# A change to a kernel

A Trainium2 kernel in raw Bass. Each change is traced through the code before it is run; then its result is given, and at the end why.

## The inputs

The reference program's inputs, by name, type and shape:

~~~text
L0_attn_x: float32 [4, 1024, 128]
L0_attn_ln_gamma: float32 [128]
L0_attn_ln_beta: float32 [128]
L0_attn_w_qkv: float32 [128, 384]
L0_attn_b_qkv: float32 [384]
L0_attn_w_out: float32 [128, 128]
L0_attn_b_out: float32 [128]
L0_ffn_Wg_s: float32 [256, 128]
L0_ffn_Wu_s: float32 [256, 128]
L0_ffn_Wd_s: float32 [128, 256]
L0_ffn_Wg: float32 [8, 256, 128]
L0_ffn_Wu: float32 [8, 256, 128]
L0_ffn_Wd: float32 [8, 128, 256]
L0_ffn_Wr: float32 [8, 128]
L0_ffn_rb: float32 [8]
L1_attn_Wq: float32 [2048, 128]
L1_attn_Wk: float32 [2048, 128]
L1_attn_Wv: float32 [2048, 128]
L1_attn_Wo: float32 [128, 2048]
L1_attn_lambda_q1: float32 [8, 128]
L1_attn_lambda_k1: float32 [8, 128]
L1_attn_lambda_q2: float32 [8, 128]
L1_attn_lambda_k2: float32 [8, 128]
L1_attn_rms_scale: float32 [256]
L1_ffn_w_gate: float32 [352, 128]
L1_ffn_w_up: float32 [352, 128]
L1_ffn_w_down: float32 [128, 352]
~~~

## The kernel

This version passes the check below. Parts that the changes do not touch are left out, as marked.

~~~python
import math
from contextlib import ExitStack
import numpy as np
import concourse.bass as bass
from concourse import mybir
F32 = mybir.dt.float32
F32R = mybir.dt.float32r
BF16 = mybir.dt.bfloat16
ALU = mybir.AluOpType
ACT = mybir.ActivationFunctionType
X = mybir.AxisListType.X
P = 128
EPS = 1e-5
BANK = 512
ds = bass.ds
def stepper(engine, semaphore, base=0):
# ... lines 17 to 24 left out
    engine.nop(nofuse=True)
def sbuf(nc, ctx, name, shape, dt=F32):
    return ctx.enter_context(nc.sbuf_tensor(name, shape, dt))
class Core:
    def __init__(self, nc, ctx, dram):
        self.nc, self.ctx, self.dram = nc, ctx, dram
        self.B, self.T, self.C = dram["x"].shape
        self.tiles = self.B * self.T // P
# ... lines 33 to 40 left out
        self.ps = ctx.enter_context(nc.psum_tensor("ps", [P, 8, BANK], F32))
# ... lines 42 to 44 left out
def semaphore(core, name):
    return core.ctx.enter_context(core.nc.semaphore(name))
class Norm:
    def __init__(self, core, ctx, name, n, groups=1):
        self.core, self.n = core, n
# ... lines 50 to 56 left out
def norm_moments(norm, dve, rows, use, group=0):
# ... lines 58 to 64 left out
def norm_rstd(norm, pool, use, group=0):
# ... lines 66 to 69 left out
    pool.tensor_tensor(norm.rstd[:, columns], norm.rstd[:, columns], norm.core.minus_half[:, 0:norm.n],
                       ALU.pow).then_inc(norm.inverse, 1)
# ... lines 72 to 80 left out
HEAD = 8
GROUP = 4
PARTS = 3
SCORE_PRODUCTS = ((0, 0), (1, 0), (2, 0), (0, 1), (1, 1), (0, 2))
STACK_HALF = 64
class Stacks:
    RING = 3
    LOADS = 2 * (PARTS + len(SCORE_PRODUCTS))
    def __init__(self, core, ctx, q_parts_dram, k_parts_dram, router):
        sb = lambda name, shape, dt=F32: sbuf(core.nc, ctx, name, shape, dt)
        self.k = sb("k_stacks", [P, self.RING, 2, core.T], BF16)
        self.q = sb("q_stacks", [P, self.RING, 2, core.T], BF16)
        self.v1 = sb("v_and_one", [P, self.RING, core.per_batch, GROUP, 32])
        pairs = GROUP * core.per_batch
        self.mx_half, self.mx = sb("maxima_of_halves", [P, 2, 2, 2, pairs // 2, 1]), sb("maxima", [P, pairs])
        self.neg_rest, self.neg_parts = sb("neg_max_rest", [pairs, P]), sb("neg_max_parts", [pairs, PARTS, P], BF16)
# ... lines 97 to 102 left out
        self.stored, self.third_part = semaphore(core, "qk_parts_stored"), semaphore(core, "qk_third_part")
        self.loaded = [semaphore(core, f"stack_loaded{r}") for r in range(self.RING)]
    def store(self, queue, b):
        heads = slice(b * GROUP * 4, (b + 1) * GROUP * 4)
        for which, dst in ((0, self.q_parts), (1, self.k_parts)):
            queue.wait_ge(self.third_part, 2 * b + which + 1)
            for part in range(PARTS):
                out = dst[part, heads] if which == 0 else dst[heads, part]
                queue.dma_start(out, self.parts[:, which, b, part, :]).then_inc(self.stored, 16)
    def load(self, queue, u, r, side):
        heads = ds(u * GROUP + 2 * side, 2)
        base = STACK_HALF * side
        row = base
        for n in range(PARTS, 0, -1):
            queue.dma_start(self.k[row:row + n * HEAD, r, :, :], self.kd[0:n * HEAD, heads]).then_inc(self.loaded[r], 16)
            row += n * HEAD
        for n, (_, part) in enumerate(SCORE_PRODUCTS):
            row = base + n * HEAD
            queue.dma_start(self.q[row:row + HEAD, r, :, :], self.qd[part, :, heads]).then_inc(self.loaded[r], 16)
def qkv_phase(core, v_units, o_units, stacks, padded_weights):
    nc, d, ps, PB, B = core.nc, core.dram, core.ps, core.per_batch, core.B
    C, T = core.C, core.T
    ONES = float(np.array([0x3F803F80], np.uint32).view(np.float32)[0])
    HT, QK, V = 0, 2, 6
    with ExitStack() as ctx:
        sb = lambda name, shape, dt=F32: sbuf(core.nc, ctx, name, shape, dt)
# ... lines 129 to 131 left out
        bv, bo = sb("b_v_rows", [P, C]), stacks.bo
        x_norm, u_norm = Norm(core, ctx, "x_norm", PB, B), Norm(core, ctx, "u_norm", PB, B)
        shift = sb("u_norm_shift", [P, B, PB])
        u, hn = stacks.u, v_units.rearrange("p u t c -> p (u t c)").rearrange("p (b t c) -> p b t c", b=B, c=C)
        hT = sb("hT", [P, 2, T])
        full = o_units.rearrange("p t u c -> p (t u c)").rearrange("p (w r t) -> p w r t", w=2, r=2)
        parts = stacks.parts = sb("qk_parts", [P, 2, B, PARTS, T], BF16)
        x_in = [semaphore(core, f"x_in{b}") for b in range(B)]
# ... lines 140 to 147 left out
        rest_made, third_part = semaphore(core, "qk_rest_made"), stacks.third_part
# ... lines 149 to 155 left out
        with nc.Block() as block:
            @block.sync
            def _(sp):
                rows = d["x"].rearrange("b (t p) c -> p b t c", p=P)
                for b in range(B):
# ... lines 161 to 163 left out
                stacks.store(sp, 0)
                sp.wait_ge(stacks.stored, 16 * 2 * PARTS)
                sp.wait_ge(stack_ones, 2 * stacks.RING)
                for side in range(2):
                    stacks.load(sp, 0, 0, side)
            @block.vector
            def _(dve):
# ... lines 171 to 191 left out
                def take_v(b):
                    dve.wait_ge(v_psum, b + 1)
                    v_rows = v_units[:, b * GROUP:(b + 1) * GROUP, :, :].rearrange("p g t c -> p t g c")
                    nc.vector.tensor_tensor(v_rows, ps[:, V:V + 2, :].rearrange("p k (t g c) -> p (k t) g c", g=GROUP, c=32),
                                            bv[:].rearrange("p (o g c) -> p o g c", o=1, g=GROUP).to_broadcast([P, PB, GROUP, 32]),
# ... lines 197 to 211 left out
                for b in range(B):
# ... lines 213 to 217 left out
            def _(pool):
# ... lines 219 to 224 left out
                pool.memset(stacks.v1[:], 0.0).then_inc(v1_zeroed, 1)
# ... lines 226 to 235 left out
                for b in range(B):
                    u_rstd(b)
                    if b + 2 < B:
                        norm_rstd(x_norm, pool, b + 2, b + 2)
                    if b == 0:
                        pool.wait_ge(v1_zeroed, 1)
                        pool.memset(stacks.v1[:, :, :, :, HEAD:HEAD + 1], 1.0).then_inc(v1_ones, 1)
                        pool.wait_ge(v1_ones, 1)
                        for r in range(stacks.RING):
                            for side in range(2):
                                row = STACK_HALF * side + 32
                                pool.memset(stacks.k[row:row + 32, r].bitcast(F32), ONES).then_inc(stack_ones, 1)
                                pool.wait_ge(stack_ones, 2 * r + side + 1)
            @block.scalar
            def _(act):
# ... lines 251 to 282 left out
                for b in range(B):
                    take_full(b)
                    if b + 1 < B:
                        take_hT(b + 1)
                    if b + 2 < B:
# ... lines 288 to 290 left out
            def _(pe):
# ... lines 292 to 302 left out
                for b in range(B):
                    pe.wait_ge(hT_ready, b + 1)
                    for which in range(2):
                        if b:
                            pe.wait_ge(qk_full, 2 * (b - 1) + which + 1)
                        for half in range(T // BANK):
                            ins = nc.tensor.matmul(ps[:, QK + 2 * which + half, :], w[:, which * C:(which + 1) * C],
                                                   hT[:, b % 2, half * BANK:(half + 1) * BANK], start=True, stop=True)
                        ins.then_inc(qk_psum, 1)
                    if b + 1 < B:
# ... lines 313 to 319 left out
def attention_phase(core, v_units, o_units, stacks, fp4_weights, router, expert_weights, later):
    nc, ps, PB, T = core.nc, core.ps, core.per_batch, core.T
    UNITS = core.B * 4
    RING = stacks.RING
    HALF = STACK_HALF
    NAT_ROWS = HEAD * len(SCORE_PRODUCTS)
    ROWS = NAT_ROWS + PARTS
    SCALE = 1.0 / math.sqrt(HEAD)
    HALVES = T // BANK
    QT = BANK // P
    PAIRS = GROUP * PB
    STEPS = HALVES * PB
    PT = 4
    S_RING, NAT, NAT_BUFS, PV = 3, 3, 2, 7
    ORDER = (0, 2, 1, 3)
    LAG = 2
    LOADS = stacks.LOADS
    EARLY = 7
    SPLIT = STEPS - 4
    cut = [EARLY + (PAIRS - EARLY) * k // SPLIT for k in range(SPLIT + 1)]
    jobs_at = [range(cut[k], cut[k + 1]) for k in range(SPLIT)] + [range(0, 1), range(1, 3), range(3, 5), range(5, EARLY)]
    def sequence(u):
        order = []
        for k in range(STEPS):
            if u + (1 if k < SPLIT else 2) < UNITS:
                order += [("max", j) for j in jobs_at[k]]
            if k == SPLIT and u + 1 < UNITS:
                order.append(("shift", 0))
            if k == LAG and u:
                order.append(("o", 1))
            if k == PB + LAG:
                order.append(("o", 0))
        return order
    first = [("max", j) for j in range(PAIRS)] + [("early", 0), ("shift", 0)] + [("early", j) for j in range(1, EARLY)]
    taken = {(-1, job): n for n, job in enumerate(first)}
    for u in range(UNITS):
# ... lines 356 to 361 stand in the diff
        sb = lambda name, shape, dt=F32: sbuf(core.nc, ctx, name, shape, dt)
        kst, qst, v1, loaded = stacks.k, stacks.q, stacks.v1, stacks.loaded
# ... lines 364 to 369 stand in the diff
        u_added = semaphore(core, "x_plus_u")
        shift_in = [semaphore(core, f"shift_loaded{r}") for r in range(RING)]
        nat_psum, nat_max = semaphore(core, "scores_by_query"), semaphore(core, "nat_free")
        mx_ready, shift = semaphore(core, "maxima_ready"), semaphore(core, "shift_steps")
# ... lines 374 to 380 stand in the diff
        last_turn = taken[UNITS - 2, ("shift", 0)]
        def units(engine, unit):
            for u in range(UNITS):
                unit(u, u // RING, u % RING, u % 2)
        def ahead(turn, r, n):
            return turn + (r + n) // RING, (r + n) % RING
        def exists(u):
            return u < UNITS
        def starts(u):
            return u == 0
        def rows_of(h):
            return HALF * (h // 2), h % 2
        def send_shift(sp, u, r):
            sp.wait_ge(shift, (u + 1) * PARTS)
            for part in range(PARTS):
                for side in range(2):
                    row = HALF * side + NAT_ROWS + part
                    sp.dma_start(qst[row:row + 1, r, :, :].rearrange("p h (t q) -> p (h t) q", q=P),
                                 neg_parts[side * PAIRS // 2:(side + 1) * PAIRS // 2, part, :]).then_inc(shift_in[r], 16)
        with nc.Block() as block:
            @block.sync
            def _(sp):
                for b in range(1, core.B):
                    stacks.store(sp, b)
                    if b < RING:
                        for side in range(2):
                            stacks.load(sp, b, b, side)
                sp.wait_ge(stacks.stored, 16 * 2 * PARTS * core.B)
                send_shift(sp, 0, 0)
                send_shift(sp, 1, 1)
                prefetch(sp, later)
                def unit(u, turn, r, odd):
                    if exists(u + 2) and not starts(u):
                        sp.wait_ge(s_psum, u * STEPS * GROUP)
                        for side in range(2):
                            stacks.load(sp, u + 2, (r + 2) % RING, side)
                    if exists(u + 1):
                        send_shift(sp, u + 1, (r + 1) % RING)
                for u in range(1, UNITS):
                    unit(u, u // RING, u % RING, u % 2)
            @block.gpsimd
            def _(pool):
                def copy_v(u):
                    if u >= RING:
                        pool.wait_ge(pv, (u - RING + 1) * STEPS + PV0)
                    pool.tensor_copy(v1[:, u % RING, :, :, 0:HEAD], v_units[:, u, :, :].rearrange(
# ... lines 427 to 436 stand in the diff
                pool.tensor_tensor(core.x[:], core.x[:], stacks.bo[:].rearrange("p (o c) -> p o c", o=1).to_broadcast(
                    [P, core.tiles, core.C]), ALU.add).then_inc(u_added, 1)
# ... lines 439 to 445 stand in the diff
                    if c < router.POOL_ROWS:
# ... lines 447 to 453 stand in the diff
                    taken_by(turn)
                    p, t, half = j // (2 * PB), j // 2 % PB, j % 2
                    bank = NAT + 2 * buf
# ... lines 457 to 463 stand in the diff
                    taken_by(turn)
                    if sent is not None:
                        dve.wait_ge(*sent)
                    m = ps[0:PAIRS, NAT + 2 * buf, 0:P]
                    nc.vector.tensor_scalar(neg_parts[:, 0, :], m, -1.0, None, ALU.mult).then_inc(shift, 1)
                    dve.wait_ge(shift, u * PARTS + 1)
# ... lines 470 to 480 stand in the diff
                def unit(u, turn, r, odd):
                    for k in range(STEPS):
                        if k == SPLIT and exists(u + 1):
                            join_halves(odd ^ 1, turn_of(u, odd, ("max", PAIRS - 1))[0])
                        if exists(u + (1 if k < SPLIT else 2)):
                            for j in jobs_at[k]:
# ... lines 487 to 495 stand in the diff
                            if c == 0:
                                dve.wait_ge(u_added, 2)
                            router.wait_oT(dve, c)
                            nc.vector.tensor_copy(router.oT[:, c % 2, :], ps[:, CHUNK_OT, :]).then_inc(router.oT_ready, 1)
                            router.add(dve, c, CHUNK_OUT)
                            if c == router.FRONT - 1:
                                dve.wait_ge(fp4_weights.arrived, 16 * len(fp4_weights.loads))
                                fp4_round(dve, fp4_rounder, stepper(dve, fp4_rounded), fp4_weights.w[:], fp4_weights.w[:])
                for j in range(PAIRS):
                    maximum(0, j, *turn_of(-1, 0, ("max", j)))
                join_halves(0, turn_of(-1, 0, ("max", PAIRS - 1))[0])
                maximum(1, 0, *turn_of(-1, 0, ("early", 0)))
                split_maxima(0, None, *turn_of(-1, 0, ("shift", 0)))
                for j in range(1, EARLY):
                    maximum(1, j, *turn_of(-1, 0, ("early", j)))
                units(dve, unit)
                divide_o(UNITS - 1, 1, *turn_of(UNITS, 0, ("o", 1)))
            @block.scalar
            def _(act):
                act.sem_inc(s_free, S0)
                def take_o(u, half, before):
                    act.wait_ge(pv, u * STEPS + (half + 1) * PB + PV0)
# ... lines 518 to 523 stand in the diff
                            before = (u - 1, odd ^ 1, ("o", 0))
                            take_o(u - 1, 1, turn_of(*before)[0])
                        if k == PB + LAG:
                            take_o(u, 0, None if starts(u) else turn_of(u, odd, ("o", 1))[0])
                        act.wait_ge(pv, u * STEPS + k + 1)
                        for i, h in enumerate(ORDER):
# ... lines 530 to 542 stand in the diff
                    for side in range(2):
                        rows = slice(HALF * side, HALF * side + NAT_ROWS)
                        ins = nc.tensor.matmul(ps[:, NAT + 2 * buf + side, :], qst[rows, r, p, t * P:(t + 1) * P],
                                               kst[rows, r, p, half * BANK:(half + 1) * BANK], start=True, stop=True)
                    ins.then_inc(nat_psum, 1)
                def transpose_maxima(u, turn, buf):
                    free_turn(turn)
                    pe.wait_ge(mx_ready, u + 1)
                    nc.tensor.transpose(ps[0:PAIRS, NAT + 2 * buf, 0:P], mx[:], core.ident[:]).then_inc(nat_psum, 1)
                def products_with_v(u, r, k, first=True, second=True):
                    half, kb = divmod(k, PB)
                    if first:
                        pe.wait_ge(s_free, u * STEPS * GROUP + (k + 1) * GROUP + S0)
                        if k == 0:
                            pe.wait_ge(v_ready, u + 1)
                        if kb == 0 and not (starts(u) and half == 0):
                            pe.wait_ge(oT_out, 2 * u + half)
                    queries = slice(0 if first else BANK // 2, BANK if second else BANK // 2)
                    for h in range(GROUP):
                        ins = nc.tensor.matmul(ps[32 * h:32 * h + 32, PV, queries], v1[:, r, kb, h, :], probs[:, k % PT, h, queries],
# ... lines 563 to 565 left out
                def transpose_o(u, half, turn, buf):
                    free_turn(turn)
                    pe.wait_ge(oT_out, 2 * u + half + 1)
                    for t in range(QT):
                        ins = nc.tensor.transpose(ps[:, NAT + 2 * buf, t * P:(t + 1) * P], oT[:, t * P:(t + 1) * P], core.ident[:])
                    ins.then_inc(nat_psum, 1)
                def unit(u, turn, r, odd):
                    pe.wait_ge(shift_in[r], 16 * 2 * PARTS * (turn + 1))
                    for k in range(STEPS):
                        half, kb = divmod(k, PB)
                        n = 1 if k < SPLIT else 2
                        jobs = list(jobs_at[k]) if exists(u + n) else []
                        if k == SPLIT and exists(u + 2):
                            next_turn, next_r = ahead(turn, r, 2)
                            pe.wait_ge(loaded[next_r], 16 * LOADS * (next_turn + 1))
                        late = k % PB == LAG
                        for i, h in enumerate(ORDER):
                            pe.wait_ge(s_free, u * STEPS * GROUP + k * GROUP + i + 1)
                            base, p = rows_of(h)
                            rows = slice(base, base + ROWS)
                            nc.tensor.matmul(ps[:, (r + k + i) % S_RING, :], kst[rows, r, p, kb * P:(kb + 1) * P],
                                             qst[rows, r, p, half * BANK:(half + 1) * BANK],
                                             start=True, stop=True).then_inc(s_psum, 1)
                            if i != 1:
                                for j in jobs[i // 2:i // 2 + 1] if i < 3 else jobs[2:]:
                                    scores_by_query((r + n) % RING, j, *turn_of(u, odd, ("max", j)))
                            if late:
                                part = (i == 3, False)
                            else:
                                part = (i == 1, i == 3)
                            if k % PB == LAG + 1 and i == 0:
                                products_with_v(u, r, k - 1 - LAG, False, True)
                            if any(part):
                                if k >= LAG:
                                    products_with_v(u, r, k - LAG, *part)
                                elif not starts(u):
                                    products_with_v(u - 1, (r - 1) % RING, STEPS + k - LAG, *part)
                        if k == SPLIT and exists(u + 1):
                            transpose_maxima(u + 1, *turn_of(u, odd, ("shift", 0)))
                        if k == LAG and not starts(u):
                            transpose_o(u - 1, 1, *turn_of(u, odd, ("o", 1)))
                        if k == PB + LAG:
# ... lines 608 to 614 stand in the diff
                            router.project_o(pe, chunk_out[k], expert_weights.w_out, CHUNK_OUT, chunk_out[k] > 0)
                pe.wait_ge(loaded[0], 16 * LOADS)
                for j in range(PAIRS):
                    scores_by_query(0, j, *turn_of(-1, 0, ("max", j)))
                pe.wait_ge(loaded[1], 16 * LOADS)
                scores_by_query(1, 0, *turn_of(-1, 0, ("early", 0)))
                transpose_maxima(0, *turn_of(-1, 0, ("shift", 0)))
                for j in range(1, EARLY):
                    scores_by_query(1, j, *turn_of(-1, 0, ("early", j)))
                units(pe, unit)
                for k in range(STEPS - LAG, STEPS):
                    products_with_v(UNITS - 1, (UNITS - 1) % RING, k)
                transpose_o(UNITS - 1, 1, *turn_of(UNITS, 0, ("o", 1)))
class Router:
    TC = BANK // P
    SLOTS = 6
    FRONT = 6
    POOL_ROWS = 4
# ... lines 633 to 635 left out
        self.core, self.C = core, core.C
# ... lines 637 to 645 left out
        self.norm = Norm(self.core, ctx, "router", self.TC, self.CHUNKS)
# ... lines 647 to 654 left out
    def transpose_o(self, pe, c, o_units, bank, reused):
        b, half = divmod(c, 2)
        if reused:
            pe.wait_ge(self.oT_ready, c)
        for t in range(self.TC):
            ins = pe.transpose(self.core.ps[:, bank, self.tile(t)],
                               o_units[:, half * self.TC + t, b * GROUP:(b + 1) * GROUP, :].rearrange("p g c -> p (g c)"), self.core.ident[:])
# ... lines 662 to 669 left out
    def transpose_z(self, pe, c):
        if c < self.POOL_ROWS:
            pe.wait_ge(self.z_pool, c + 1)
        elif c in self.ACT_ROWS:
# ... lines 674 to 708 left out
    def take_zT(self, act, c, zb, zH):
# ... lines 710 to 712 left out
        act.copy(zb[:, c % 2, :], self.core.ps[:, self.z_bank(c), :]).then_inc(self.zb_ready, 1)
        act.copy(zH[:, c * BANK:(c + 1) * BANK], self.core.ps[:, self.z_bank(c), :]).then_inc(self.zH_done, 1)
# ... lines 715 to 730 left out
    def take_logits(self, dve, c, logits, rb):
        E = logits.shape[2]
        dve.wait_ge(self.lg_psum, c + 1)
        dve.tensor_tensor(logits[:, self.tiles(c), :], self.core.ps[:, self.LOGITS + c % 2, 0:self.TC * E].rearrange("p (t e) -> p t e", e=E),
                          rb[:].rearrange("p (o e) -> p o e", o=1).to_broadcast([P, self.TC, E]), ALU.add).then_inc(self.lg_done, 1)
    def deviation(self, pool, c):
        norm, shift = self.norm, self.shift[:, c, :]
# ... lines 738 to 749 left out
def router_phase(core, router, o_units, w, zH, zL, logits, wrT, rb, route, diff_weights):
    OT, OUT = 0, 2
    with ExitStack() as ctx:
        zb = sbuf(core.nc, ctx, "z_chunk_T", [P, 2, BANK])
        last = range(router.FRONT, router.CHUNKS)
        with core.nc.Block() as block:
            @block.tensor
            def _(pe):
                for c in last:
                    router.transpose_o(pe, c, o_units, OT + c % 2, False)
# ... lines 760 to 771 left out
            def _(act):
                for c in last:
                    router.wait_oT(act, c)
                    act.copy(router.oT[:, c % 2, :], core.ps[:, OT + c % 2, :]).then_inc(router.oT_ready, 1)
# ... lines 776 to 787 left out
            def _(dve):
                router.vector_rows(dve, 5)
                diff_weights.dots(dve)
                for n, c in enumerate(last):
# ... lines 792 to 813 left out
def transpose_jobs(core, name, arrived, loads, jobs):
    nc, ps = core.nc, core.ps
    BANKS = 8
    made = semaphore(core, name + "_transposed")
    out = [semaphore(core, name + "_copied_scalar"), semaphore(core, name + "_copied_vector")]
    steps, scalar, vector, last = [0, 0], [], [], []
    for n, (sources, dst, low) in enumerate(jobs):
# ... lines 821 to 826 left out
        elif n % 2 == 0:
# ... lines 828 to 837 left out
    with nc.Block() as block:
        @block.tensor
        def _(pe):
            if loads:
                pe.wait_ge(arrived, 16 * loads)
            for n, (sources, _dst, _low) in enumerate(jobs):
# ... lines 844 to 847 left out
                for i, src in enumerate(sources):
# ... lines 849 to 851 left out
        def _(act):
            for n in scalar:
                act.wait_ge(made, n + 1)
                nc.scalar.copy(jobs[n][1], bank(n)).then_inc(out[0], 1)
# ... lines 856 to 865 left out
class DifferentialRows:
    def __init__(self, core, ctx):
        self.core = core
        self.TC = BANK // P
        self.CHUNKS = core.tiles // self.TC
        sb = lambda name, shape, dt=F32: sbuf(core.nc, ctx, name, shape, dt)
        self.norm = Norm(core, ctx, "diff", self.TC, self.CHUNKS)
# ... lines 873 to 887 left out
        norm, tiles, shift = self.norm, self.tiles(c), self.shift[:, c, :]
# ... lines 889 to 910 left out
    def high(self, act, c):
        act.wait_ge(self.zT_psum, c + 1)
        self.core.nc.scalar.copy(self.zH[:, self.columns(c)], self.zT).then_inc(self.high_done, 1)
# ... lines 914 to 917 left out
class Route:
    GROUPS = 4
    def __init__(self, core, ctx, weight, logits):
        sb = lambda name, shape, dt=F32: sbuf(core.nc, ctx, name, shape, dt)
        N, E = core.tiles, logits.shape[2]
        self.core, self.weight, self.logits, self.E = core, weight, logits, E
# ... lines 924 to 941 left out
    def weights(self, dve, g):
# ... lines 943 to 947 left out
        for _ in range(2):
            step(dve.tensor_reduce(best, left, X, ALU.max))
            step(dve.tensor_tensor(eq, left, best.to_broadcast(wide), ALU.is_equal))
            step(dve.tensor_tensor(eq, eq, rank[:].to_broadcast(wide), ALU.mult))
            step(dve.tensor_reduce(best, eq, X, ALU.max))
            step(dve.tensor_tensor(hot, eq, best.to_broadcast(wide), ALU.is_equal))
# ... lines 954 to 959 left out
        E, I, _ = d["L0_ffn_Wg"].shape
# ... lines 961 to 976 left out
def experts_phase(core, raw, fp4, o_units, router, later, diff, diff_weights, maps):
    nc, d, ps, C = core.nc, core.dram, core.ps, core.C
    E, I, _ = d["L0_ffn_Wg"].shape
# ... lines 980 to 984 left out
    with ExitStack() as ctx:
        sb = lambda name, shape, dt=F32: sbuf(core.nc, ctx, name, shape, dt)
# ... lines 987 to 1005 left out
        router_phase(core, router, o_units, raw.w_out, zH, zL, logits, wrT, raw.rb, route, diff_weights)
# ... lines 1007 to 1013 left out
        job_at = {m: n for n, m in enumerate(job_slots)}
        choices = (NE + 5, 2 * NE + 5, 4 * NE + 5)
        assert len(job_slots) == len(diff_weights.jobs)
        with nc.Block() as block:
# ... lines 1018 to 1021 left out
            def _(pe):
                pe.sem_inc(y_psum, RING)
# ... lines 1024 to 1031 left out
                for c in range(CHUNKS):
                    for e in range(NE):
# ... lines 1034 to 1051 left out
                        if e == TRANSPOSES and c:
                            pe.wait_ge(diff_weights.taken, 1 + sum(m > slot for slot in job_slots))
# ... lines 1054 to 1074 left out
            def _(dve):
                dve.sem_inc(h_done, RING)
                dve.sem_inc(y_done, 1)
# ... lines 1078 to 1116 left out
class DifferentialWeights:
    INIT = 0.8 - 0.6 * math.exp(-0.3)
    BANK_USED = 7
    def __init__(self, core, ctx):
        d, C = core.dram, core.C
        H, DH = d["L1_attn_lambda_q1"].shape
        self.core, self.H, self.DH, self.C = core, H, DH, C
        sb = lambda name, shape: sbuf(core.nc, ctx, name, shape)
# ... lines 1125 to 1139 left out
        self.made, self.taken, self.Mh_ready = semaphore(core, "diff_w_psum"), semaphore(core, "diff_w_taken"), semaphore(core, "M_head_ready")
        self.jobs = [(self.maps, i) for i in range(H // 2)] + [(self.out_transposes, i) for i in range(H // 2)]
        self.jobs += [(self.projections, i) for i in range(H // 4)] + [(self.value_transposes, i) for i in range(H // 2)]
        self.ps = core.ps[:, self.BANK_USED, :]
    def place_projections(self, ctx):
        sb = lambda name, shape, dt=F32: sbuf(self.core.nc, ctx, name, shape, dt)
        C = self.C
# ... lines 1147 to 1160 left out
    def take_first_M(self, pool):
        pool.wait_ge(self.taken, 1 + self.H // 2)
        self.take_M(pool, 0, 0, 0)
    def place_lambda(self, ctx):
        sb = lambda name, shape: sbuf(self.core.nc, ctx, name, shape)
# ... lines 1166 to 1179 left out
    def negative(self, dve):
# ... lines 1181 to 1186 left out
        dve.tensor_copy(self.rep[:], lam[:].to_broadcast([self.H, P])).then_inc(self.steps, 1)
# ... lines 1188 to 1190 left out
    def take_lambda(self, dve):
        dve.wait_ge(self.lam_psum, 1)
        dve.tensor_copy(self.nlam[:], self.ps[:, 0:self.H]).then_inc(self.taken, 1)
    def produce(self, n, pe):
        if n == 0:
            pe.wait_ge(self.arrived, 16 * len(self.loads))
        pe.wait_ge(self.taken, n + 1)
# ... lines 1198 to 1205 left out
    def keep(self, n, to, source, act, scale=1.0):
        act.wait_ge(self.made, n + 1)
        act.mul(to, source, scale).then_inc(self.taken, 1)
# ... lines 1209 to 1221 left out
    def out_transposes(self, n, i, pe=None, act=None, dve=None):
# ... lines 1223 to 1225 left out
        if dve:
# ... lines 1227 to 1231 left out
            ins.then_inc(self.taken, 1)
# ... lines 1233 to 1248 left out
def differential_phase(core, raw, fp4, fp4_weights, rows, maps, out):
    nc, d, ps, PB, B, T, C = core.nc, core.dram, core.ps, core.per_batch, core.B, core.T, core.C
    H, DH = d["L1_attn_lambda_q1"].shape
    HALVES = T // BANK
    G = BANK // P
    T_BANK, F, UY, O = 4, 5, 6, 7
    with ExitStack() as ctx:
        sb = lambda name, shape, dt=F32: sbuf(core.nc, ctx, name, shape, dt)
        W, Wh, Mh, nlam = raw.W, raw.Wh, raw.Mh, raw.nlam
        zH, zL = (v.rearrange("p (b t) -> p b t", b=B) for v in (rows.zH, rows.zL))
        norm, diff_rows = rows.norm, rows
# ... lines 1260 to 1267 left out
        I, J = fp4.I, fp4.J
# ... lines 1269 to 1281 left out
        tail = LastTiles(core, ctx, fp4, f_norm, (B - 1) * PB)
# ... lines 1283 to 1291 left out
        Mh_ready, Wh_ready, z_split, DT_split = raw.Mh_ready, semaphore(core, "WG_head_ready"), semaphore(core, "z_tiles_split"), semaphore(core, "DT_low_ready")
# ... lines 1293 to 1300 left out
        S0, D0, DT0, DTP0, UP0, U0, Y0, YP0, O0, OP0, DL0 = 2, 2, 2, 3, 2, 1, 1, 1, 1, 5, 1
        def heads(engine, slot, finish):
            for it in range(B * H):
                last, own, next_head = divmod(it - 1, H), divmod(it, H), divmod(it + 1, H)
                for t in range(PB):
                    slot(it, it % 2, t, last if it else None, own, next_head if it + 1 < B * H else None, it >= FIRST, it > FIRST)
# ... lines 1307 to 1313 left out
        with nc.Block() as block:
            @block.tensor
            def _(pe):
                pe.wait_ge(f_padded, 1)
                for s, n in ((y_psum, YP0), (dt_psum, DTP0), (u_psum, UP0), (o_psum, OP0)):
                    pe.sem_inc(s, n)
                def make_y(it, parity, q, groups, z_batch):
                    half, m = divmod(q, 2)
# ... lines 1322 to 1326 left out
                    columns = slice(half * BANK, (half + 1) * BANK)
# ... lines 1328 to 1363 left out
                def fp4_turn(tile, turn):
                    pe.wait_ge(f_free, tile * TURNS + turn + 1)
                    if turn == TURN_Z:
                        pe.wait_ge(zs, (tile + 1) * Z_STEPS)
                        ins = nc.tensor.transpose(ps[:, F, 0:P], f_z4[:, 0, :], core.ident[:])
                    elif turn == TURN_GATE:
                        ins = nc.tensor.matmul(ps[:, F, 0:I], f_z4T[:], fp4.wg[:, 0:I], start=True, stop=True)
                    elif turn == TURN_UP:
                        ins = nc.tensor.matmul(ps[:, F, 0:I], f_z4T[:], fp4.wu[:, 0:I], start=True, stop=True)
                    elif turn == TURN_HT:
# ... lines 1374 to 1386 left out
                def slot(it, parity, t, last, own, next_head, starts, ends):
# ... lines 1388 to 1393 left out
                    for m in range(2):
# ... lines 1395 to 1399 left out
                        halves = [slice(c * BANK, (c + 1) * BANK) for c in range(HALVES)]
                        for c, keys in enumerate(halves):
# ... lines 1402 to 1405 left out
                        for c, keys in enumerate(halves):
# ... lines 1407 to 1430 left out
                def finish():
                    it = B * H
# ... lines 1433 to 1436 left out
                    pe.wait_ge(s_free, 2 * n + S0)
# ... lines 1438 to 1472 left out
            def _(act):
                for s, n in ((s_free, S0), (dt_out, DT0)):
                    act.sem_inc(s, n)
                def high_y(it, parity, q):
                    half, m = divmod(q, 2)
                    act.wait_ge(y_psum, it * 4 + q + 1 + YP0)
                    nc.scalar.copy(yH[:, m, half * BANK:(half + 1) * BANK], ps[:, y_bank(it, q), :]).then_inc(yH_ready, 1)
                def copy_DT(n, t, um, j):
# ... lines 1481 to 1483 left out
                    if j == 1:
                        act.wait_ge(DT_split, n + DL0)
                        nc.scalar.copy(raw.DT_whole[:], ps[:, T_BANK, :])
                    nc.scalar.copy((DT, DT_high)[j][:, t // G, :, (t % G) * P:(t % G + 1) * P],
                                   ps[:, T_BANK, :].rearrange("p (k q) -> p k q", q=P)).then_inc(dt_out, 1)
                def copy_u(um, g):
                    act.wait_ge(u_psum, um + 1 + UP0)
                    act.wait_ge(o_psum, um * G + 1)
                    nc.scalar.copy(uH[:, g, :], ps[:, UY, :]).then_inc(u_high, 1)
# ... lines 1493 to 1500 left out
                def fp4_turns(it, t, starts, ends):
                    if ends and t == 0:
                        tile = it - FIRST - 1
                        act.wait_ge(f_psum, tile * TURNS + TURN_Z + 1)
                        nc.scalar.copy(f_z4T[:], ps[:, F, 0:P]).then_inc(f_free, 1)
# ... lines 1506 to 1510 left out
                    if ends and t == 5:
                        tile = it - FIRST - 1
                        act.wait_ge(f_psum, tile * TURNS + TURN_HT + 1)
                        nc.scalar.copy(f_h4T[:], ps[:, F, 0:J * P]).then_inc(f_free, 1)
# ... lines 1515 to 1544 left out
                def finish():
                    it = B * H
# ... lines 1547 to 1575 left out
            def _(dve):
                nc.vector.memset(f_h4[:, :, I:], 0.0).then_inc(f_padded, 1)
                for s, n in ((D_ready, D0), (y_free, Y0), (u_free, U0), (o_free, O0), (f_free, 1)):
                    dve.sem_inc(s, n)
                def low_y(it, parity, q):
                    half, m = divmod(q, 2)
                    cols = slice(half * BANK, (half + 1) * BANK)
# ... lines 1583 to 1592 left out
                def combine(n, t, h):
                    dve.wait_ge(s_free, 2 * n + 2 + S0)
# ... lines 1595 to 1638 left out
                def fp4_scaled(buf, x, steps):
                    nc.vector.tensor_tensor(blocked(buf.scaled[:]), rows(x[:]), buf.inverse[:].to_broadcast(wide(buf)),
# ... lines 1641 to 1650 left out
                def fp4_out(buf, out, steps):
                    nc.vector.tensor_tensor(rows(out), blocked(buf.scaled[:]), buf.scale[:].to_broadcast(wide(buf)),
# ... lines 1653 to 1664 left out
                def start_tile(it, t):
# ... lines 1666 to 1669 left out
                    elif t == 6:
# ... lines 1671 to 1681 left out
                    elif t == 7:
# ... lines 1683 to 1692 left out
                def end_tile(it, t):
# ... lines 1694 to 1707 left out
                    elif t == 3:
# ... lines 1709 to 1718 left out
                    elif t == 6:
# ... lines 1720 to 1725 left out
                def slot(it, parity, t, last, own, next_head, starts, ends):
                    n = it * PB + t
                    dve.sem_inc(slot_begun, 1)
# ... lines 1729 to 1761 left out
                def finish():
                    it = B * H
                    n = (it - 1) * PB
                    add_last = lambda k: add(n + k, k, B - 1, k % G)
                    dve.sem_inc(slot_begun, 1)
# ... lines 1767 to 1812 left out
            def _(pool):
# ... lines 1814 to 1825 left out
                def weight(n, t):
# ... lines 1827 to 1832 left out
                    step(pool.tensor_tensor(root[:, c], mean[:, c], core.minus_half[:, 0:1], ALU.pow))
                    pool.tensor_tensor(root[:, c], root[:, c], inv[:, t, 0:1], ALU.mult).then_inc(weigh, 1)
                def tile_rstd(tile):
# ... lines 1836 to 1838 left out
                    pool.tensor_tensor(f_rstd[:], f_rstd[:], core.minus_half[:, 0:1], ALU.pow).then_inc(f_rsteps, 1)
# ... lines 1840 to 1854 left out
                def weights_of_two(n, t):
# ... lines 1856 to 1861 left out
                    step(pool.tensor_tensor(root[:, c], mean[:, c], core.minus_half[:, 0:2], ALU.pow))
# ... lines 1863 to 1875 left out
                pool.sem_inc(DT_split, DL0)
# ... lines 1877 to 1879 left out
            def _(sp):
                stored = semaphore(core, "x_stored")
                out_tiles = out.rearrange("b (t p) c -> p (b t) c", p=P)
                def store(first, n):
                    sp.dma_start(out_tiles[:, first:first + n, :], core.x[:, first:first + n, :]).then_inc(stored, 16)
# ... lines 1885 to 1893 left out
                sp.wait_ge(stored, 16 * (B - 1 + 1 + (PB - G) // 2))
# ... lines 1895 to 1900 left out
    def __init__(self, core, ctx, name, n, rows=1):
# ... lines 1902 to 1938 left out
        I = d["L1_ffn_w_gate"].shape[0]
# ... lines 1940 to 1953 left out
        I = core.dram["L1_ffn_w_gate"].shape[0]
        J = -(-I // P)
        self.I, self.J = I, J
# ... lines 1957 to 1961 left out
class LastTiles:
    def __init__(self, core, ctx, fp4, norm, first):
        self.core, self.fp4, self.first, self.norm = core, fp4, first, norm
# ... lines 1965 to 1967 left out
        I, J, C, G = fp4.I, fp4.J, core.C, self.G
        sb = lambda name, shape, dt=F32: sbuf(core.nc, ctx, name, shape, dt)
# ... lines 1970 to 2023 left out
    def copy_z(self, act, g):
        act.wait_ge(self.z_psum, g + 1)
        act.copy(self.z4T[:], self.core.ps[:, self.Z, :]).then_inc(self.zT_ready, 1)
# ... lines 2027 to 2032 left out
    def copy_h(self, act, n):
        act.wait_ge(self.h_psum, n + 1)
        act.copy(self.h4T[:, n % 2, :], self.core.ps[:, self.HT + n % 2, 0:self.fp4.J * P]).then_inc(self.hT_free, 1)
# ... lines 2036 to 2042 left out
        t, I = n % self.G, self.fp4.I
# ... lines 2044 to 2067 left out
def program(nc, args, out):
# ... lines 2069 to 2071 left out
    with ExitStack() as ctx:
        core = Core(nc, ctx, dram)
# ... lines 2074 to 2083 left out
        o_units = core.arena[:, units * core.per_batch * 32:].rearrange("p (t u c) -> p t u c", t=core.per_batch, c=32)
        q_parts = nc.dram_tensor("q_parts_dram", [PARTS, units * GROUP, HEAD, core.T], BF16, kind="Internal").ap()
        k_parts = nc.dram_tensor("k_parts_dram", [units * GROUP, PARTS, HEAD, core.T], BF16, kind="Internal").ap()
        expert_weights = ExpertWeights(core, ctx)
        with ExitStack() as attention:
            stacks = Stacks(core, attention, q_parts, k_parts, router)
# ... lines 2090 to 2110 left out
~~~

## The check

Each version is built for the chip and then run in the instruction-level simulator with its race detector on. The run must end, and the outputs must be finite and agree with the reference within bounds. A version can fail by a data race, a semaphore race, a deadlock, NaN or inf, wrong values, a read of memory that it has not written, or a refusal by the build. The simulator fills memory that was never written with NaN and refuses most reads of bytes that still belong to an earlier tile.

## Change 1, to the kernel above

~~~diff
--- before.py
+++ after.py
@@ -356,6 +356,10 @@
         for job in sequence(u):
             taken[u, job] = len(taken)
     taken[UNITS, ("o", 1)] = len(taken)
+    scalar_turns = sorted(t for (u, job), t in taken.items() if job[0] == "o" and u - job[1] < UNITS - 1)
+    scalar_done = {t: n + 1 for n, t in enumerate(scalar_turns)}
+    def vector_done(turn):
+        return turn + 1 - sum(t <= turn for t in scalar_turns)
     def turn_of(u, odd, job):
         return taken[u, job], taken[u, job] % NAT_BUFS
     with ExitStack() as ctx:
@@ -364,6 +368,10 @@
         probs = sb("probs", [P, PT, GROUP, BANK])
         oT = sb("oT", [P, BANK])
         recip = sb("recip", [P, HALVES, QT, GROUP, 1])
+        o_rows, o_inverse = sb("o_rows", [P, HALVES, QT * GROUP, HEAD + 1]), sb("o_inverse", [P, HALVES, QT * GROUP, 1])
+        minus_one = sb("minus_one", [P, QT * GROUP, 1])
+        o_copied, o_inverted, o_made = semaphore(core, "o_rows_copied"), semaphore(core, "o_inverse_ready"), semaphore(core, "o_rows_normed")
+        ones_set = semaphore(core, "minus_one_set")
         mx_half, mx, neg_rest, neg_parts = stacks.mx_half, stacks.mx, stacks.neg_rest, stacks.neg_parts
         fp4_rounder = Fp4Buffers(core, ctx, "fp4_weights", fp4_weights.n, 3)
         fp4_rounded = semaphore(core, "fp4_weights_rounded")
@@ -374,7 +382,7 @@
         s_psum, s_free = semaphore(core, "scores_by_key"), semaphore(core, "scores_free")
         pv, oT_out = semaphore(core, "probs_free"), semaphore(core, "oT_copied")
         norm, v_ready = semaphore(core, "o_norm_steps"), semaphore(core, "v_unit_ready")
-        S0, NAT0, PV0 = S_RING, NAT_BUFS, PT
+        S0, PV0 = S_RING, PT
         CHUNK_OT, CHUNK_OUT = NAT + 1, NAT + 3
         chunk_T = {2 * c: c for c in range(router.FRONT)}
         chunk_out = {2 * c + 1: c for c in range(router.FRONT)}
@@ -427,10 +435,21 @@
                         "p t (h d) -> p t h d", d=HEAD)).then_inc(v_ready, 1)
                 def lower_parts(u, turn):
                     pool.wait_ge(shift, u * PARTS + 1)
-                    pool.wait_ge(nat_max, turn + 1 + NAT0)
+                    pool.wait_ge(nat_max, vector_done(turn))
                     pool.tensor_copy(neg_parts[:, 1, :], neg_rest[:]).then_inc(shift, 1)
                     pool.wait_ge(shift, u * PARTS + 2)
                     pool.tensor_tensor(neg_parts[:, 2, :], neg_rest[:], neg_parts[:, 1, :], ALU.subtract).then_inc(shift, 1)
+                def normalize(u, half):
+                    n = 2 * u + half
+                    pool.wait_ge(o_copied, n + 1)
+                    pool.tensor_tensor(o_inverse[:, half], o_rows[:, half, :, HEAD:HEAD + 1], minus_one[:], ALU.pow).then_inc(o_inverted, 1)
+                    pool.wait_ge(o_inverted, n + 1)
+                    out = o_units[:, half * QT:(half + 1) * QT, u, :].rearrange("p t (h d) -> p t h d", d=HEAD)
+                    by_tile = lambda v: v.rearrange("p (t h) c -> p t h c", h=GROUP)
+                    pool.tensor_tensor(out, by_tile(o_rows[:, half, :, 0:HEAD]),
+                                       by_tile(o_inverse[:, half]).to_broadcast([P, QT, GROUP, HEAD]), ALU.mult).then_inc(o_made, 1)
+                pool.memset(minus_one[:], -1.0).then_inc(ones_set, 1)
+                pool.wait_ge(ones_set, 1)
                 copy_v(0)
                 pool.tensor_tensor(core.x[:], core.x[:], stacks.u[:], ALU.add).then_inc(u_added, 1)
                 pool.wait_ge(u_added, 1)
@@ -439,7 +458,11 @@
                 lower_parts(0, turn_of(-1, 0, ("shift", 0))[0])
                 for u in range(UNITS - 1):
                     copy_v(u + 1)
+                    if u:
+                        normalize(u - 1, 1)
                     lower_parts(u + 1, turn_of(u, u % 2, ("shift", 0))[0])
+                    normalize(u, 0)
+                normalize(UNITS - 2, 1)
                 pool.wait_ge(u_added, 2)
                 for c in range(router.FRONT):
                     router.deviation(pool, c)
@@ -447,7 +470,6 @@
                         router.pool_rows(pool, c)
             @block.vector
             def _(dve):
-                dve.sem_inc(nat_max, NAT0)
                 def taken_by(turn):
                     dve.wait_ge(nat_psum, turn + 1)
                 def maximum(own, j, turn, buf):
@@ -457,7 +479,7 @@
                     nc.vector.tensor_reduce(mx_half[:, own, half, :, p * PB + t, :], ps[:, bank:bank + 2, :],
                                             X, ALU.max).then_inc(nat_max, 1)
                 def join_halves(own, last):
-                    dve.wait_ge(nat_max, last + 1 + NAT0)
+                    dve.wait_ge(nat_max, vector_done(last))
                     flat = lambda half: mx_half[:, own, half].rearrange("p x j o -> p (x j o)")
                     nc.vector.tensor_tensor(mx[:], flat(0), flat(1), ALU.max).then_inc(mx_ready, 1)
                 def split_maxima(u, sent, turn, buf):
@@ -470,11 +492,10 @@
                     nc.vector.scalar_tensor_tensor(neg_rest[:], m, -1.0, neg_parts[:, 0, :],
                                                    ALU.mult, ALU.subtract).then_inc(nat_max, 1)
                 def divide_o(u, half, turn, buf):
-                    m = 2 * u + half
                     taken_by(turn)
                     o = ps[:, NAT + 2 * buf, :].rearrange("p (t h c) -> p t h c", t=QT, h=GROUP)
                     nc.vector.reciprocal(recip[:, half], o[:, :, :, HEAD:HEAD + 1]).then_inc(norm, 1)
-                    dve.wait_ge(norm, m + 1)
+                    dve.wait_ge(norm, half + 1)
                     out = o_units[:, half * QT:(half + 1) * QT, ds(u, 1), :].rearrange("p t o (h d) -> p (t o) h d", d=HEAD)
                     nc.vector.tensor_tensor(out, o[:, :, :, 0:HEAD], recip[:, half].to_broadcast([P, QT, GROUP, HEAD]),
                                             ALU.mult).then_inc(nat_max, 1)
@@ -487,9 +508,7 @@
                                 maximum(odd ^ (k < SPLIT), j, *turn_of(u, odd, ("max", j)))
                         if k == SPLIT and exists(u + 1):
                             split_maxima(u + 1, (shift_in[r], 16 * 2 * PARTS * (turn + 1)), *turn_of(u, odd, ("shift", 0)))
-                        if k == LAG and not starts(u):
-                            divide_o(u - 1, 1, *turn_of(u, odd, ("o", 1)))
-                        if k == PB + LAG:
+                        if k == PB + LAG and not exists(u + 1):
                             divide_o(u, 0, *turn_of(u, odd, ("o", 0)))
                         if k in chunk_out and not exists(u + 1):
                             c = chunk_out[k]
@@ -518,6 +537,13 @@
                     if before is not None:
                         act.wait_ge(nat_psum, before + 1)
                     nc.scalar.copy(oT[:], ps[:, PV, :]).then_inc(oT_out, 1)
+                def copy_o(u, half, turn, buf):
+                    n = 2 * u + half
+                    act.wait_ge(nat_psum, turn + 1)
+                    if n >= 2:
+                        act.wait_ge(o_made, n - 1)
+                    o = ps[:, NAT + 2 * buf, :].rearrange("p (x c) -> p x c", c=32)
+                    act.copy(o_rows[:, half], o[:, :, 0:HEAD + 1]).then_inc(o_copied, 1)
                 def unit(u, turn, r, odd):
                     for k in range(STEPS):
                         if k == LAG and not starts(u):
@@ -530,13 +556,21 @@
                             act.wait_ge(s_psum, u * STEPS * GROUP + k * GROUP + i + 1)
                             nc.scalar.activation(probs[:, k % PT, h, :], ps[:, (r + k + i) % S_RING, :], ACT.Exp,
                                                  scale=SCALE).then_inc(s_free, 1)
+                            if i == 0 and k == LAG + 1 and not starts(u):
+                                copy_o(u - 1, 1, *turn_of(u, odd, ("o", 1)))
+                            if i == 0 and k == PB + LAG + 1 and exists(u + 1):
+                                copy_o(u, 0, *turn_of(u, odd, ("o", 0)))
                 units(act, unit)
                 take_o(UNITS - 1, 1, turn_of(UNITS - 1, 0, ("o", 0))[0])
             @block.tensor
             def _(pe):
                 pe.sem_inc(pv, PV0)
                 def free_turn(turn):
-                    pe.wait_ge(nat_max, turn + 1)
+                    last = turn - NAT_BUFS
+                    if last in scalar_done:
+                        pe.wait_ge(o_copied, scalar_done[last])
+                    elif last >= 0:
+                        pe.wait_ge(nat_max, vector_done(last))
                 def scores_by_query(r, j, turn, buf):
                     p, t, half = j // (2 * PB), j // 2 % PB, j % 2
                     free_turn(turn)
@@ -608,7 +642,8 @@
                             transpose_o(u, 0, *turn_of(u, odd, ("o", 0)))
                         if k in chunk_T and not exists(u + 1):
                             if k == 0:
-                                pe.wait_ge(nat_max, last_turn + 1 + NAT0)
+                                pe.wait_ge(nat_max, vector_done(last_turn))
+                                pe.wait_ge(o_made, 2 * (UNITS - 4))
                                 pe.wait_ge(expert_weights.arrived, 16 * len(expert_weights.loads))
                             router.transpose_o(pe, chunk_T[k], o_units, CHUNK_OT, chunk_T[k] > 0)
                         if k in chunk_out and not exists(u + 1):
~~~

### Trace

1. Hunks in order.
 - Tables: `scalar_turns`, `scalar_done` and `vector_done` are built from `taken`.
 - New SBUF tensors `o_rows` [P,2,16,9], `o_inverse` [P,2,16,1] and `minus_one` [P,16,1]; four new semaphores.
 - `NAT0` and `dve.sem_inc(nat_max, NAT0)` go.
 - Pool: `lower_parts` waits on `vector_done(turn)`; `normalize` is new, with a memset and calls in the unit loop.
 - DVE: `join_halves` recounts; `divide_o` waits `norm` at `half + 1` and is kept only for the last unit.
 - ACT: `copy_o` is new, after the first activation at k = LAG+1 and k = PB+LAG+1.
 - PE: `free_turn` chooses a semaphore; the first router chunk gains a wait on `o_made`.

2. Which turns are scalar? The filter is `job[0] == "o" and u - job[1] < UNITS - 1`. Key `(u, ("o", 1))` carries unit u-1 and `(u, ("o", 0))` carries unit u, so the filter selects units 0..UNITS-2, both halves. ACT calls `copy_o(u - 1, 1)` for u from 1 to UNITS-1 and `copy_o(u, 0)` while `exists(u + 1)`: the same set. DVE keeps (UNITS-1, 0) at k = PB+LAG and (UNITS-1, 1) after `units(dve, unit)`. Every turn has exactly one consumer.

3. Do the counts match completion order? The turns sort as (0,0), (0,1), (1,0) and so on, and ACT issues `copy_o` in that order, so `scalar_done` 1, 2, 3 equals `o_copied`. DVE emits max, shift and its remaining o turns in `sequence` order, each with one `nat_max` increment, so `vector_done(t)` is the count once all vector turns up to t are finished. Only DVE now increments `nat_max`, only ACT `o_copied` and only Pool `o_made`; the queues of all three are FIFO in the Trainium skill's PSUM page. No wait can be met by a foreign increment.

4. `free_turn`: `last = turn - NAT_BUFS`. Turns 0 and 1 have negative `last` and wait for nothing, as the seed of two once allowed. For turn 2, `nat_max >= vector_done(0)` = 1. Turn s+2 after a scalar turn s waits `o_copied >= scalar_done[s]`; turn s+3 waits for vector turn s+1. A buffer's older turns were awaited when turn `last` itself was issued. Buffers occupy banks 3,4 and 5,6, so, the router chunks apart, ACT reading bank 3 or 5 meets PE and DVE only in the other buffer.

5. The end. Let X be `last_turn`, the shift of UNITS-2. No max follows it, because at k >= SPLIT the job needs u+2 < UNITS, and at k < SPLIT, in the last unit, it needs u+1 < UNITS. Then X+1 is o(UNITS-2,1), scalar; X+2 is o(UNITS-1,0); X+3 is o(UNITS-1,1). PE waits for vector X before X+2, and `o_copied >= 2*(UNITS-1)` before X+3. ACT reaches that count at k = LAG+1 of the last unit. This closes.

6. Could the router chunks collide in PSUM? They write banks 4 and 6. Those banks were last used by max turns, all vector and all at or below X, and PE waits `nat_max >= vector_done(last_turn)`. The outstanding scalar copies touch only banks 3 and 5. Closed by that wait.

7. Do the chunks read finished `o_units`? c = 0..5 gives b = 0..2, hence units 0..11. `o_made >= 2 * (UNITS - 4)` covers units 0..UNITS-5 in both halves, which is 0..11 for the four-batch shape (UNITS = 16) and more for a larger one. Chunks 1..5 follow on the same PE stream. Units 12 and up are read in `router_phase`, in a later Block; inside this one Pool's last normalization is `normalize(UNITS - 2, 1)`.

8. `copy_o` data: the transposed bank has column t*128 + 32*h + c, so `(x c)` with c=32 gives x = t*4+h, 16 rows; columns 0..8 are the eight values and the sum. All are written: `oT` comes whole from bank PV and four transposes fill 512 columns. The wait `nat_psum >= turn + 1` precedes the read. Output [P,16,9] matches `o_rows[:, half]`. ACT may read PSUM and write SBUF.

9. `normalize` operands: [P,16,1] pow [P,16,1] into [P,16,1], all SBUF, so Pool does not touch PSUM. `minus_one` is set and awaited through `ones_set`. Pool already uses `ALU.pow` with two tensors in `norm_rstd`. The multiply is [P,4,4,8] on every operand after `by_tile`, and (t h) matches x. The `o_inverted >= n + 1` wait orders the two Pool instructions. The result is value times sum^-1, the same quotient as before.

10. Reuse of `o_rows[half]`: copy n waits `o_made >= n - 1`, meaning normalization n-2 is finished. Pool's order is (0,0), (0,1), (1,0): iteration 0 runs `normalize(0,0)`, iteration 1 runs `normalize(0,1)` then `normalize(1,0)`. So the count n+1 follows index n. Rewriting `o_inverse[half]` is ordered too, since `o_copied >= n + 1` came after ACT saw `o_made >= n - 1`.

11. Does the new chain deadlock? With UNITS=16, PB=8, STEPS=16, SPLIT=12, take middle unit u=5.
 - Pool: `copy_v(6)` needs unit 3's products, finished in unit 4's first steps. `normalize(4,1)` needs ACT at k=3 of unit 5. `lower_parts(6)` needs the shift at k=12. `normalize(5,0)` needs k=11.
 - ACT at k=3: `copy_o(4,1)`, n=9, needs `o_made >= 8`, index 7 = (3,1), which Pool did before `lower_parts(5)`. PE entered unit 5 only after `shift_in`, hence after that.
 - ACT at k=11: n=10 needs index 8 = (4,0), immediately after `lower_parts(5)`.
 - PE issues `transpose_o` at the end of k=2, before the k=3 score that ACT's activation needs, so `copy_o` never waits for a later PE instruction. At k=2, i=3, PE needs `s_free` for activation k=2, i=0 only.
 - PE's second max at k=3 waits for `o_copied`; by then score i=0 is issued, which is all ACT needs.
 No cycle appears. At the end, Pool's `normalize(14,1)` needs unit 15, k=3, whose printed PE waits do not depend on Pool's later router work.

12. Removed DVE waits: `taken_by` and `norm` for earlier units. Did they order `mx_half`? `join_halves` reads buffer odd^1 at SPLIT of u, and that buffer is rewritten at k >= SPLIT of u+1. Between them DVE waits `nat_max >= vector_done(last)` in the next join, on an increment issued after the earlier read. `mx` is overwritten only after later `nat_psum` waits, and `neg_parts` still waits on `sent`. `recip` is used once per half; its `norm` counts are 1 and 2, matching `half + 1`.

13. Neighbours on ACT: `take_o` still waits for the preceding transpose through `nat_psum`. `lower_parts` still waits for the `neg_rest` write, counted by its own shift turn. Growth is 1152 + 128 + 64 = 1344 bytes per partition; the total cannot be formed from the printed lines, nor can the number of semaphores.

14. No fault was found. The riskiest new access is PE's read of `o_units` rows now written by Pool, closed by `pe.wait_ge(o_made, 2 * (UNITS - 4))`; next is the scalar turn's bank reuse, closed by `o_copied` in `free_turn`. The remaining risk lies in unprinted totals. The forecast is a pass.

Verdict before the run: it passes the check (chance of passing: 88 in 100).

### Result

The version failed with a data race.

~~~text
RaceCondition: Single-core race (core 0)
READ(qk_parts) without proper synchronization with prior op WRITE(minus_one) which is Pool instruction #42, but this READ is only synchronized with Pool instructions through #41. The current op is SDMA packets on HWDGE queue of SP (qSPDynamicHW) engines 0,1,2,3,4,5,6,7,8,9,10,11,12,13,14,15 (#85 on engine 0).
Prior Instruction I-1081 :  PL Memset out=[dt.float32@minus_one_set:[[16, 128], [1, 16]]] mode=Const constant=3212836864  update:S[minus_one_set]++1
Current Instruction I-694 :  SP DMACopy out=[dt.bfloat16@q_parts_dram_set+1441792:[[1024, 128], [1, 1024]]] in=[dt.bfloat16@qk_parts_set+11264:[[24576, 128], [1, 1024]]] queue=qSPDynamicHW mode=Copy oob_is_err=True cce_op=AluOpType.bypass single_packet=False ant_dge_precooked=True  update:S[qk_parts_stored]+=16
~~~

## Trying a fix

The message pairs Pool memset #42 of `minus_one` (3212836864 is -1.0) with an SP store reading `qk_parts` at 11264 = 11*1024: `which` 0, `b` 3, `part` 2. `qkv_phase` allocates `qk_parts` on its own `ExitStack`, which closes at its end. `attention_phase` reuses those bytes, while SP still runs `stacks.store(sp, b)` for `b` 1 to 3. Older tensors there are first written behind `shift_in`, hence behind SP's `stored` wait. The added `pool.memset(minus_one[:], -1.0)` opens Pool's stream behind nothing. Pool must see every store complete before the memset. Moving it behind `lower_parts(0, ...)` alone would not do: `shift` follows loads for units 0 and 1, not the last store. `o_rows` and `o_inverse` are written only after `shift_in`, so they need no mending.

~~~diff
--- before.py
+++ after.py
@@ -449,4 +449,5 @@
                     pool.tensor_tensor(out, by_tile(o_rows[:, half, :, 0:HEAD]),
                                        by_tile(o_inverse[:, half]).to_broadcast([P, QT, GROUP, HEAD]), ALU.mult).then_inc(o_made, 1)
+                pool.wait_ge(stacks.stored, 16 * 2 * PARTS * core.B)
                 pool.memset(minus_one[:], -1.0).then_inc(ones_set, 1)
                 pool.wait_ge(ones_set, 1)
~~~

The wait asks for 384, the total of all 24 stores, so no later increment can race with it and every read of `qk_parts` precedes the memset. SP's stores wait only on `third_part`, and SP itself passes this count before it needs Pool's `shift`, so no cycle arises. No space or semaphore is added. The remaining risk is a second fault in `normalize`, `copy_o` or the recounted turns, hidden until now; their printed waits close. A pass is likely. Chance of passing: 86 in 100.

The patched version passed the check.

The pass confirms that the early memset was the fault and that no second fault lay behind it for the check; the patched version was not run on a chip. The added wait cures the race: all stores complete before Pool writes `minus_one`. Standing first in Pool's stream, it also holds back `copy_v(0)`, both additions into `core.x` and `lower_parts(0, ...)`, which do not touch `qk_parts`, so their overlap with the stores is given up. The lines that raise `third_part` are left out, so it is the run, not the printed code, that shows that the stores complete and the new wait ends.

## Why change 1 failed

The rule, from the code and the message, is that freed bytes may not be rewritten before their last reader is done. Before the change, SP's wait on `stacks.stored` ahead of `send_shift` protected them. The Trainium skill's DMA page says the full count means all data has landed, so the sources have been read. A chip could be harmed: the skill's architecture page says engines run in parallel and synchronize only through semaphores, so -1.0 could be stored as part of q (not run).

The trace in hindsight. Step 9 went wrong. It closed the new buffer with "`minus_one` is set and awaited through `ones_set`", which orders only the later readers behind the memset. It assumed that a newly allocated tensor has no earlier user. Step 13 added the 64 bytes of `minus_one` to the growth but did not ask whose bytes they had been.

Two printed lines showed the danger: `parts = stacks.parts = sb("qk_parts", ...)` under the inner `ExitStack`, and `queue.dma_start(out, self.parts[:, which, b, part, :])`, run by SP in the attention block.

The counts for the moved turns in steps 2 to 5 and the reuse order in step 10 hold on recount, and the patched version keeps that machinery. Step 14 ranked the wrong access as riskiest, and its sentence that the remaining risk lies in unprinted totals was false: the fault lay in printed lines.

To carry over. When a change adds a tensor to a phase that reuses an earlier phase's SBUF, check whether any DMA or engine may still use the freed tensors, and whether the new tensor's first write is ordered after that use, directly or through other waits; for a DMA such as SP's store here, start that order from its completion semaphore.
